# A change to a kernel

A Trainium2 kernel in raw Bass. Each change is traced through the code before it is run; then its result is given, and at the end why.

## The inputs

The reference program's inputs, by name, type and shape:

~~~text
x: float32 [4, 256, 128]
ctx_1024: float32 [4, 256, 128]
fside_1xSxS2_0: float32 [1, 256, 256]
fside_SxS2_0: float32 [256, 256]
mask_Bx1xSxS2_ik1: int32 [4, 1, 256, 256]
mask_BxS2_bk0: bool [4, 256]
g_xattn: float32 [4]
g_ffn: float32 [4]
L0_xattn_adj: float32 [256, 256]
L0_xattn_Wq: float32 [128, 128]
L0_xattn_bq: float32 [128]
L0_xattn_Wk: float32 [128, 128]
L0_xattn_bk: float32 [128]
L0_xattn_Wv: float32 [128, 128]
L0_xattn_bv: float32 [128]
L0_xattn_Wo: float32 [128, 128]
L0_xattn_bo: float32 [128]
L0_ffn_weight: float32 [128, 128]
L0_ffn_bias: float32 [128]
L1_xattn_in_proj_w: float32 [384, 128]
L1_xattn_in_proj_b: float32 [384]
L1_xattn_out_proj_w: float32 [128, 128]
L1_xattn_out_proj_b: float32 [128]
L1_ffn_w_r1: float32 [128, 32]
L1_ffn_b_r1: float32 [32]
L1_ffn_w_r2: float32 [32, 8]
L1_ffn_b_r2: float32 [8]
L1_ffn_w_h1: float32 [128, 32]
L1_ffn_b_h1: float32 [32]
L1_ffn_w_h2: float32 [32, 1]
L1_ffn_b_h2: float32 [1]
L1_ffn_expert_w1: float32 [8, 256, 64]
L1_ffn_expert_b1: float32 [8, 64]
L1_ffn_expert_w2: float32 [8, 64, 384]
L1_ffn_expert_b2: float32 [8, 384]
L1_ffn_w_s1: float32 [256, 64]
L1_ffn_b_s1: float32 [64]
L1_ffn_w_s2: float32 [64, 384]
L1_ffn_b_s2: float32 [384]
L1_ffn_shared_weight: float32 []
L1_ffn_w_f1: float32 [128, 256]
L1_ffn_b_f1: float32 [256]
L1_ffn_w_f2: float32 [256, 128]
L1_ffn_b_f2: float32 [128]
L1_ffn_integration_weight: float32 [128]
L1_ffn_mu: float32 [128]
L2_xattn_Wq: float32 [128, 128]
L2_xattn_bq: float32 [128]
L2_xattn_Wk: float32 [128, 128]
L2_xattn_bk: float32 [128]
L2_xattn_Wv: float32 [128, 128]
L2_xattn_bv: float32 [128]
L2_xattn_Wo: float32 [128, 128]
L2_xattn_bo: float32 [128]
L2_ffn_w_gate: int32 [384, 128]
L2_ffn_w_up: int32 [384, 128]
L2_ffn_w_down: int32 [128, 384]
L3_xattn_Wq: float32 [128, 512]
L3_xattn_Wkv: float32 [128, 1024]
L3_xattn_Wout: float32 [512, 128]
L3_xattn_gm: float32 [128]
L3_xattn_bm: float32 [128]
L3_xattn_gl: float32 [128]
L3_xattn_bl: float32 [128]
L3_ffn_w_gate: float32 [128, 8]
L3_ffn_c_fc: float32 [8, 128, 384]
L3_ffn_c_proj: float32 [8, 192, 128]
~~~

## The kernel

This version passes the check below. Parts that the changes do not touch are left out, as marked.

~~~python
from contextlib import ExitStack
import concourse.bass as bass
from concourse import mybir
P = 128
B, S, D = 4, 256, 128
TOK = B * S
NT = TOK // P
TPB = S // P
NC = TOK // 512
H16, DH = 16, 8
PAD = 32
HG = P // PAD
NG = H16 // HG
PW = NG * P
VW = H16 * DH + PAD - DH
# ... lines 16 to 27 left out
LG = 16
UNITS = 64
# ... lines 30 to 63 left out
    put("we1v", NE * HID1 + HID1)
    put("we2", (NE // 2 + 1) * 3 * D)
    put("be2", (NE + 1) * 3)
    put("wf1", 2 * D)
    put("wf2", 2 * D)
    put("wq3", IN3)
    put("wk3", IN3)
    put("wv3", IN3)
    put("wo3", 4 * D)
    put("wg", NE)
    put("wfc", NE * FF3)
    put("wpj", NE * 2 * D)
    return table, at
COL, NCOL = columns()
EDGES = [0, COL["wk1"][0], COL["wr1"][0], COL["wq3"][0], COL["wg"][0], NCOL]
CI, _at = {}, 0
for _n, _w in [("bk0", 1), ("bk1", 1), ("bk2", 1), ("bq0", 1), ("bq1", 1), ("bq2", 1),
               ("bv0", 4), ("bv1", 4), ("bv2", 4), ("br1", 1),
               ("bh1", 1), ("bh2", 1), ("be1", 5), ("bf1", 2), ("bf2", 1), ("iw", 1), ("mu", 1),
               ("sw", 1), ("gm", 1), ("bm", 1), ("gl", 1), ("bl", 1)]:
    CI[_n] = (_at, _w)
    _at += _w
LAG, PV_T, OTR_T, SEL_T, OUT_T = 3, 8, 9, 13, 27
PT_SLOTS = 7
LATER = [(S, 2 * S), (2 * S, 4 * S)]
REST = TOK - S
HE_AT, HE_N = [0, 9, 15], [9, 6, 6]
# ... lines 91 to 97 stand in the diff
UN = (NE,) + tuple(range(NE))
SP_SLOTS = 13
PAIR1 = ((4,), (0, 6), (0, 2), ())
PAIR2 = ((0, 4, 6), (4,), (0, 4), (2, 6))
ADDS1 = ((0, 1, 2, 3, 4, 6, 7), (2, 3, 0, 4, 5, 6), (0, 2, 4, 5, 6, 7), (0, 1, 2, 3, 4, 5, 6, 7))
ADDS2 = ((0, 2, 3, 4, 6), (0, 1, 2, 3, 4, 6, 7), (0, 2, 3, 4, 6, 7), (0, 1, 2, 4, 5, 6))
def nth(e):
    return UN.index(e) + 1
def program(nc, x_in, ctx_in, ctxT_in, w_in, adj_in, mask_in, pad_in, wint_in, out):
    with ExitStack() as stack:
        def sb(name, shape, dt=F32):
            return stack.enter_context(nc.sbuf_tensor(name, shape, dt))
        def sem(name):
            return stack.enter_context(nc.semaphore(name))
        bank = [stack.enter_context(nc.psum_tensor(f"bank{i}", [P, 512], F32)) for i in range(8)]
        W = sb("W", [P, NCOL])
        X = sb("X", [P, NT, D])
        XN = sb("XN", [P, NT, D])
        XT = sb("XT", [P, TOK])
        CT = sb("CT", [P, TOK])
        ADJ = sb("ADJ", [P, 3, TPB, S])
        PADW = sb("PADW", [P, B * S // 4], I32)
        PADM = PADW[:, :].bitcast(U8).rearrange("p (b k) -> p b k", b=B)
        ADJM = sb("ADJM", [P, B, TPB, S])
        WINT = sb("WINT", [P, 3, HID2], I32)
        ARENA = sb("ARENA", [P, 20480])
        RING = sb("RING", [P, 14, 512])
        small = sb("small", [P, 848])
        NMX = sb("NMX", [P, 2 * UNITS])
        SUMS = sb("SUMS", [P, 2 * UNITS])
        def w(name, a=0, b=None, rows=P, row0=0):
            at, width = COL[name]
            return W[row0:row0 + rows, at + a:at + (width if b is None else b)]
        def col(name, i=0, rows=P):
            at = COL["cols"][0] + CI[name][0] + i
            return W[0:rows, at:at + 1]
        ident = w("ident")
        MASK = ARENA[:, 12288:14336].bitcast(I32).rearrange("p (b q k) -> p b q k", b=B, q=TPB)
        ROWS = w("expert_row").bitcast(BF16)
        GATE = small[:, 0:8]
# ... lines 138 to 143 stand in the diff
        RSTD = small[:, 96:104]
        VE = small[:, 104:112]
        HALF = small[:, 112:120]
        AMAX = small[:, 120:122]
        AMAXR = small[:, 122:124]
        SCL = small[:, 124:126]
        UNS = small[:, 128:129]
        SWC = small[:, 130:131]
        SWI = small[:, 131:132]
        LOG = small[:, 140:204].rearrange("p (t e) -> p t e", t=NT)
        EXPL = small[:, 204:268].rearrange("p (t e) -> p t e", t=NT)
        SEL = small[:, 268:332].rearrange("p (t e) -> p t e", t=NT)
        SELB = small[:, 332:396].rearrange("p (t e) -> p t e", t=NT)
        WT8 = small[:, 396:460].rearrange("p (t e) -> p t e", t=NT)
        DEN = small[:, 468:476]
        RDEN = small[:, 476:484]
        RDEN3 = RDEN.rearrange("p (t o) -> p t o", o=1)
        NML = small[:, 484:492].rearrange("p (t o) -> p t o", o=1)
        IDXF = small[:, 492:508].rearrange("p (t k) -> p t k", t=NT)
        IWH = small[:, 536:537]
        BH2H = small[:, 535:536]
        QS = ARENA[:, 0:8192].bitcast(BF16).rearrange("p (h t) -> p h t", h=H16)
        KS = ARENA[:, 8192:12288].bitcast(BF16).rearrange("p (j t) -> p j t", j=H16 // 2)
        V = ARENA[:, 14336:14336 + NT * VW].rearrange("p (t f) -> p t f", t=NT)
        KFS = [ARENA[:, 15616:15616 + REST], ARENA[:, 15616:15616 + REST], ARENA[:, 12288:12288 + REST]]
        QF = ARENA[:, 16384:16384 + REST]
        KP = ARENA[:, 17152:18304].bitcast(BF16).rearrange("p (w t) -> p w t", w=3)
        QP = ARENA[:, 18304:19456].bitcast(BF16).rearrange("p (w t) -> p w t", w=3)
        Q32 = ARENA[:, 0:8192].rearrange("p (h t) -> p h t", h=H16)
        K32 = ARENA[:, 8192:12288].rearrange("p (j t) -> p j t", j=H16 // 2)
        BOR = small[3 * PAD:P, 720:848]
        ONE_AT = 3 * PAD + DH
        QT3 = ARENA[:, 0:4096].rearrange("p (g t) -> p g t", g=4)
        KT3 = ARENA[:, 4096:12288].rearrange("p (g b k) -> p g b k", g=4, b=B)
        V3 = ARENA[:, 12288:20480].rearrange("p (b t f) -> p b t f", b=B, t=4)
# ... lines 179 to 194 left out
        WBF = small[:, 540:572].bitcast(BF16).rearrange("p (t e) -> p t e", t=NT)
        BE2H = small[:, 508:535]
# ... lines 197 to 211 left out
        def SBANK(n):
            return bank[(0, 1, 7)[n % 3]]
# ... lines 214 to 233 left out
        MX2 = small[:, 460:468].rearrange("p (t o) -> p t o", o=1)
        s_ld = [sem(f"s_ld{i}") for i in range(len(EDGES) - 1)]
        s_ldx = sem("s_ldx")
        s_ldc = sem("s_ldc")
        s_ldcx = sem("s_ldcx")
        s_ldm = sem("s_ldm")
        s_ldw = sem("s_ldw")
        s_out = sem("s_out")
        s_dve = sem("s_dve")
        s_pool = sem("s_pool")
        s_set = sem("s_set")
        s_gate = sem("s_gate")
        s_var = sem("s_var")
        s_rstd = sem("s_rstd")
        s_xn = sem("s_xn")
        s_fa, s_ea = sem("s_fa"), sem("s_ea")
        s_fb, s_eb = sem("s_fb"), sem("s_eb")
        s_fd, s_ed = sem("s_fd"), sem("s_ed")
        s_adjm = sem("s_adjm")
        s_fk, s_ek = sem("s_fk"), sem("s_ek")
        s_kp = sem("s_kp")
        s_bk, s_bkq = sem("s_bk"), sem("s_bkq")
        s_hf, s_he = sem("s_hf"), sem("s_he")
        s_ldm2, s_ldm3 = sem("s_ldm2"), sem("s_ldm3")
        s_qp = sem("s_qp")
        s_kw, s_ks, s_kr = sem("s_kw"), sem("s_ks"), sem("s_kr")
        s_qw = [sem(f"s_qw{k}") for k in range(len(LATER))]
# ... lines 261 to 267 stand in the diff
        s_t = sem("s_t")
        s_te, s_to = sem("s_te"), sem("s_to")
        s_x = sem("s_x")
        s_am, s_amr = sem("s_am"), sem("s_amr")
        s_q8 = sem("s_q8")
        s_log = sem("s_log")
        s_far = sem("s_far")
        s_el = sem("s_el")
        s_wt = sem("s_wt")
        s_sel = sem("s_sel")
        s_f6 = sem("s_f6")
        s_h = [sem(f"s_h{p}") for p in range(4)]
        s_sp = [sem(f"s_sp{p}") for p in range(4)]
        s_gt = [sem(f"s_gt{p}") for p in range(4)]
        s_at = {p: sem(f"s_at{p}") for p in (2, 3)}
        s_rf = [sem(f"s_rf{p}") for p in range(4)]
        s_hl = [sem(f"s_hl{p}") for p in range(4)]
        s_tt = {p: sem(f"s_tt{p}") for p in (2, 3)}
        s_t1 = [sem(f"s_t1{p}") for p in range(4)]
        s_t2 = [sem(f"s_t2{p}") for p in range(4)]
        s_p1 = [sem(f"s_p1{p}") for p in range(4)]
        s_p2 = [sem(f"s_p2{p}") for p in range(4)]
        s_a1 = [sem(f"s_a1{p}") for p in range(4)]
        s_a2 = [sem(f"s_a2{p}") for p in range(4)]
        s_pad = sem("s_pad")
        s_nerr = sem("s_nerr")
        s_xnext = sem("s_xnext")
        s_int = sem("s_int")
# ... lines 296 to 307 left out
        scratch = [nc.dram_tensor(f"scratch{i}", (H16 * 6 * DH, TOK), BF16, kind="Internal").ap() for i in range(6)]
# ... lines 309 to 363 left out
        def half(c):
            return slice(c * 512, (c + 1) * 512)
        @block.sync
        def _(sp):
            sp.dma_start(CT[:, :], ctxT_in).then_inc(s_ldc, 16)
            sp.dma_start(W[:, 0:EDGES[1]], w_in[:, 0:EDGES[1]]).then_inc(s_ld[0], 16)
            sp.dma_start(X[:, :, :], x_in).then_inc(s_ldx, 16)
            sp.dma_start(ADJ[:, 0, :, :], adj_in[:, 0, :, :]).then_inc(s_ldm, 16)
            sp.dma_start(MASK[:, 0, :, :], mask_in[:, 0, :, :]).then_inc(s_ldm, 16)
            sp.dma_start(MASK[:, 1:B, :, :], mask_in[:, 1:B, :, :]).then_inc(s_ldm2, 16)
            sp.dma_start(PADW[:, :], pad_in).then_inc(s_ldm2, 16)
            def write(side, parts, slots, t0, t1, ready, n_ready, written):
                rows = scratch[side].rearrange("(h i d) t -> i h d t", h=H16, i=6)
                for part in range(3):
                    sp.wait_ge(ready, n_ready + part + 1)
                    for i in slots[part]:
                        sp.dma_start(rows[i][:, :, t0:t1], parts[:, part, t0 - S:t1 - S]).then_inc(written, 16)
            def read(side, dst, t0, t1, written, n_written, done):
                sp.wait_ge(written, n_written)
                rows = scratch[side].rearrange("(j e r) t -> e r j t", e=2, r=6 * DH)
                for e in range(2):
                    sp.dma_start(dst(e)[:, :, t0:t1], rows[e][:, :, t0:t1]).then_inc(done, 16)
            def write_keys(a):
                write(a, KP, ((0, 1, 2), (3, 4), (5,)), S, TOK, s_kp, 3 * a, s_kw)
            def read_keys(a):
                read(a, lambda e: KS[64 * e:64 * e + 48, :, :], S, 2 * S, s_kw, 96 * (a + 1), s_ks)
            def queries(a):
                for k, (t0, t1) in enumerate(LATER):
                    write(3 + a, QP, ((0, 3, 5), (1, 4), (2,)), t0, t1, s_qp, 3 * (len(LATER) * a + k), s_qw[k])
                    read(3 + a, lambda e: QS[64 * e:64 * e + 48, e::2, :], t0, t1, s_qw[k], 96 * (a + 1), s_qs[k])
                    if k == 0:
                        read(a, lambda e: KS[64 * e:64 * e + 48, :, :], 2 * S, TOK, s_kw, 96 * (a + 1), s_kr)
            write_keys(0)
            sp.wait_ge(s_zero, 1)
            read_keys(0)
            queries(0)
            sp.dma_start(ADJ[:, 1:3, :, :], adj_in[:, 1:3, :, :]).then_inc(s_ldm3, 16)
            for i in range(1, 5):
                sp.dma_start(W[:, EDGES[i]:EDGES[i + 1]], w_in[:, EDGES[i]:EDGES[i + 1]]).then_inc(s_ld[i], 16)
            sp.dma_start(WINT[:, :, :], wint_in).then_inc(s_ldw, 16)
            write_keys(1)
            sp.wait_ge(s_s, UNITS)
            read_keys(1)
            queries(1)
            write_keys(2)
            sp.wait_ge(s_zero, 2)
            read_keys(2)
            queries(2)
            sp.wait_ge(s_fa, PV_AT[2] + UNITS // 4)
            sp.dma_start(CX, ctx_in).then_inc(s_ldcx, 16)
            for c in range(NC):
                sp.wait_ge(s_x, c + 1)
                sp.dma_start(out[:, 4 * c:4 * c + 4, :], X[:, 4 * c:4 * c + 4, :]).then_inc(s_out, 16)
            sp.wait_ge(s_out, 16 * NC)
        @block.gpsimd
        def _(pool):
            n_link, n_ln = [0], [0]
            def link(ins):
                n_link[0] += 1
                ins.then_inc(s_pool, 1)
                pool.wait_ge(s_pool, n_link[0])
            def root(a=0, b=NT):
                n_ln[0] += 1
                pool.wait_ge(s_var, n_ln[0])
                nc.gpsimd.tensor_tensor(RSTD[:, a:b], VE[:, a:b], HALF[:, a:b], ALU.pow).then_inc(s_rstd, 1)
            def roots():
                root(0, TPB)
                root(TPB, NT)
            def masks(a, b0, b1):
                if a > 0:
                    pool.wait_ge(s_ldm3, 16)
                if a == 2:
                    pool.wait_ge(s_set, 3)
                for b in range(b0, b1):
                    if a == 0:
                        pool.wait_ge(s_set, 3 + b)
                    else:
                        pool.wait_ge(s_max, 2 * UNITS * (a - 1) + 32 * (b + 1))
                    for q in range(TPB):
                        if a == 0:
                            i = b * TPB + q
                            link(nc.gpsimd.tensor_scalar(ADJM[:, b, q, :], ADJM[:, b, q, :], NANQ[:, i:i + 1], None,
                                                         ALU.add))
                        elif a == 2:
                            link(nc.gpsimd.tensor_scalar(ADJM[:, b, q, :], PADM[:, b, :], -BIG, NANB[:, b:b + 1],
                                                         ALU.mult, ALU.add))
                        else:
                            link(nc.gpsimd.tensor_scalar(ADJM[:, b, q, :], PADM[:, b, :], -BIG, None, ALU.mult))
                        nc.gpsimd.tensor_tensor(ADJM[:, b, q, :], ADJM[:, b, q, :], ADJ[:, a, q, :],
                                                ALU.add).then_inc(s_adjm, 1)
            def clear_queries(h0, h1):
                link(nc.gpsimd.memset(Q32[:, h0:h1, P:4 * P], 0.0))
            def clear_keys():
                link(nc.gpsimd.memset(K32[:, :, P:4 * P], 0.0))
# ... lines 458 to 463 stand in the diff
                    pool.wait_ge(done, n + 1)
                    link(nc.gpsimd.tensor_tensor(src, src, parts[:, 0, :], ALU.subtract))
                if second:
                    nc.gpsimd.tensor_copy(parts[:, 1, :], src).then_inc(done, 1)
                    pool.wait_ge(done, n + 2)
                    nc.gpsimd.tensor_tensor(parts[:, 2, :], src, parts[:, 1, :], ALU.subtract).then_inc(done, 1)
            def key_parts(a, first=True, second=True):
                pool.wait_ge(s_ek, (6, 10, 12)[a])
                pool.wait_ge(s_kw, 96 * a)
                three_parts(KFS[a], KP, s_kp, 3 * a, first, second)
            def query_parts(a):
                for k, (t0, t1) in enumerate(LATER):
                    pool.wait_ge(s_he, HE_AT[a] + 3 + k)
                    pool.wait_ge(s_qw[k], 96 * a)
                    cut = slice(t0 - S, t1 - S)
# ... lines 479 to 484 stand in the diff
            pool.wait_ge(s_adjm, TPB)
# ... lines 486 to 496 stand in the diff
            nc.gpsimd.partition_all_reduce(AMAXR[:, 0:1], AMAX[:, 0:1], P,
                                           bass.bass_isa.ReduceOp.max).then_inc(s_amr, 1)
            roots()
            pool.wait_ge(s_xn, 3 * NT)
            key_parts(1)
# ... lines 502 to 508 stand in the diff
            pool.wait_ge(s_kp, 9)
            nc.gpsimd.memset(RH[32:33, :], 1.0).then_inc(s_pad, 1)
            pool.wait_ge(s_pad, 1)
            masks(2, 3, B)
            def add1(p, e):
                h, k = half(p % NC), ADDS1[p].index(e)
                acc = VEL if p < NC else BACC
                if e in PAIR1[p]:
                    pool.wait_ge(s_p1[p], PAIR1[p].index(e) + 1)
                else:
                    pool.wait_ge(s_t1[p], nth(e))
                if k >= 1:
                    pool.wait_ge(s_a1[p], k)
                nc.gpsimd.tensor_tensor(acc[:, h], SP_OF(p, NE) if k == 0 else acc[:, h], SP_OF(p, e),
                                        ALU.add).then_inc(s_a1[p], 1)
            def add2(p, e):
                h, k = half(p % NC), ADDS2[p].index(e)
                if e in PAIR2[p]:
                    pool.wait_ge(s_p2[p], PAIR2[p].index(e) + 1)
                else:
                    pool.wait_ge(s_t2[p], nth(e))
                if k >= 1:
                    pool.wait_ge(s_a2[p], k)
                nc.gpsimd.tensor_tensor(GACC[:, h], AT_OF(NE) if k == 0 else GACC[:, h], AT_OF(e),
                                        ALU.add).then_inc(s_a2[p], 1)
            add1(0, 0)
# ... lines 535 to 554 left out
            add2(1, 4)
            add2(1, 6)
            add1(1, 6)
            add2(1, 7)
            add1(2, 0)
            add2(2, 0)
            add2(2, 2)
            add2(2, 3)
            add1(2, 2)
            add1(2, 4)
            add1(2, 5)
            add2(2, 4)
            add2(2, 6)
            add2(2, 7)
            add2(3, 0)
            add2(3, 1)
            add1(2, 6)
            add1(2, 7)
            add1(3, 0)
            add1(3, 1)
            add2(3, 2)
            add2(3, 4)
            add2(3, 5)
            add1(3, 2)
            add1(3, 3)
            add1(3, 4)
            add1(3, 5)
            add1(3, 6)
            add1(3, 7)
            add2(3, 6)
            pool.wait_ge(s_xnext, 2 * NC)
            clear_queries(10, H16)
            pool.wait_ge(s_int, 2 * NC)
            roots()
            pool.wait_ge(s_xn, 5 * NT)
            clear_keys()
# ... lines 591 to 596 stand in the diff
            root(0, FAST)
            root(FAST, NT)
            for _ in range(3):
                root()
            root(0, FAST)
            root(FAST, NT)
        @block.scalar
        def _(act):
            ra, rb, rk, rd, rh = rings()
            def empty_xt(cuts=[(0, 512), (512, 1024)]):
                for a, b in cuts:
                    nc.scalar.activation(XT[:, a:b], ra.take(act)[:, 0:b - a], ACT.Copy).then_inc(s_ea, 1)
            def keys(a):
                for t0, t1 in KEY_CUTS:
                    nc.scalar.activation(KFS[a][:, t0 - S:t1 - S], rk.take(act)[:, 0:t1 - t0], ACT.Identity,
                                         bias=col(f"bk{a}")).then_inc(s_ek, 1)
            def first_keys(a, g0, g1):
                for g in range(g0, g1):
                    nc.scalar.activation(K32[:, 2 * g:2 * g + 2, 0:P],
                                         rk.take(act)[:, 0:S].rearrange("p (k c) -> p k c", k=2), ACT.Identity,
                                         bias=BKQ[:, g, a:a + 1]).then_inc(s_ek, 1)
            def first_queries(a, g0, g1, ring, done):
                for g in range(g0, g1):
                    nc.scalar.activation(Q32[:, 2 * g:2 * g + 2, 0:P],
                                         ring.take(act)[:, 0:S].rearrange("p (k c) -> p k c", k=2), ACT.Identity,
                                         bias=BKQ[:, g, 3 + a:4 + a], scale=float(DH) ** -0.5).then_inc(done, 1)
            def later_xt():
                for t0, t1 in LATER:
                    nc.scalar.activation(XT[:, t0:t1], rh.take(act)[:, 0:t1 - t0], ACT.Copy).then_inc(s_he, 1)
            def later_queries(a):
                for t0, t1 in LATER:
                    nc.scalar.activation(QF[:, t0 - S:t1 - S], rh.take(act)[:, 0:t1 - t0], ACT.Identity,
                                         bias=BQS[:, a:a + 1], scale=float(DH) ** -0.5).then_inc(s_he, 1)
# ... lines 630 to 638 left out
            def latents():
                for G in range(LG + 2):
                    if G < LG:
                        for j in range(4):
# ... lines 643 to 646 left out
                            nc.scalar.activation(LP_OF(u), bank[j][:, :], ACT.Exp, bias=NMX[:, u:u + 1],
                                                 accum_out=SUMS[:, u:u + 1]).then_inc(l_exp, 1)
# ... lines 649 to 654 left out
                    if 1 <= G < LG + 1:
# ... lines 656 to 664 left out
            def attention(a):
                three = a == 3
                base = UNITS * a
# ... lines 668 to 709 left out
                for t in range(UNITS + OTR_T):
                    if t < UNITS:
                        n = base + t
# ... lines 713 to 720 left out
                        act.wait_ge(s_max, 2 * n + 2)
                        if n >= 4:
                            act.wait_ge(s_t, n - 3)
                        for q in range(2):
                            nc.scalar.activation(P_OF(n)[:, q * S:(q + 1) * S], S_OF(n)[:, q, :], ACT.Exp,
                                                 bias=NMX[:, 2 * t + q:2 * t + q + 1], scale=-1.0,
                                                 accum_out=SUMS[:, 2 * t + q:2 * t + q + 1]
                                                 ).then_inc(s_exp, 1)
                    u = t - LAG
                    if 0 <= u < UNITS and u % 4 == 2:
                        n = base + u
# ... lines 732 to 735 left out
                    if t >= OTR_T and (t - OTR_T) % 4 == 0 and (t - OTR_T) // 4 < UNITS // 4:
                        g = (t - OTR_T) // 4
                        G = base // 4 + g
# ... lines 739 to 856 left out
            act.wait_ge(s_int, 2 * NC)
# ... lines 858 to 885 left out
        def _(pe):
# ... lines 887 to 895 left out
            def turn(src, t0=0, t1=NT, ring=ra, full=s_fa):
                for t in range(t0, t1):
                    if (t - t0) % 4 == 0:
                        bk = ring.fill(pe)
                    pe.wait_ge(s_xn, NT * n_xn[0] + t + 1)
# ... lines 901 to 909 left out
            def biases():
                at = COL["cols"][0] + CI["bk0"][0]
                for h in range(H16):
                    g, j = h // HG, h % HG
                    mm = nc.tensor.matmul(bank[5][PAD * j:PAD * j + PAD, 6 * g:6 * g + 6],
                                          w("ident", DH * h, DH * h + PAD), W[:, at:at + 6], start=True, stop=True)
                mm.then_inc(s_bk, 1)
            def heads(out, name, g, rhs):
                for j in range(HG):
                    f = DH * (HG * g + j)
# ... lines 920 to 925 left out
            def first_keys(a, g0, g1):
                for g in range(g0, g1):
                    heads(rk.fill(pe)[:, 0:S], f"wk{a}", g, CT[:, 0:S]).then_inc(s_fk, 1)
            def first_queries(a, g0, g1, ring, full):
                for g in range(g0, g1):
# ... lines 931 to 950 left out
            def latents():
                for G in range(LG + 2):
                    if G < LG:
# ... lines 954 to 960 left out
                    if G >= 2:
# ... lines 962 to 975 left out
                        for j in range(4):
                            r, q = 64 * (j % 2), S + j // 2 * P
                            mm = nc.tensor.matmul(bank[7][r:r + 64, q:q + P],
                                                  SUMS[:, 4 * H + j:4 * H + j + 1].to_broadcast([P, 64]),
                                                  ident, start=True, stop=True)
                        mm.then_inc(l_pv, 1)
                    if 1 <= G < LG + 1:
# ... lines 983 to 993 left out
                    if G == LG + 1:
# ... lines 995 to 1003 left out
            def attention(a):
                three = a == 3
                base = UNITS * a
# ... lines 1007 to 1039 left out
                for t in range(UNITS + SEL_T):
                    if t < UNITS:
                        n = base + t
                        b, j, g = t // 16, t % 4, t // 4 % 4
                        h = 4 * g + j
                    if t < UNITS and b == 0 and t % 2 == 0:
                        if j == 0 and g < 2:
                            pe.wait_ge(s_ek, rk.n - 1 + g)
                        elif j == 0:
                            pe.wait_ge(s_he, HE_AT[a] + HE_N[a] - 3 + g)
                        if n >= 2:
                            pe.wait_ge(s_max, 2 * n - 2)
                        for q in range(2):
                            for i in range(2):
                                r = slice(PAD * (j + i), PAD * (j + i) + DH)
                                mm = nc.tensor.matmul(
                                    SBANK(n + i)[:, q * S:(q + 1) * S].rearrange("p (k c) -> p k c", k=2),
                                    Q32[r, 2 * g + q, 0:P], K32[r, 2 * g:2 * g + 2, 0:P], start=True, stop=True)
                                if q == 1:
                                    mm.then_inc(s_s, 1)
                    if t == 1:
                        for t0, t1 in LATER:
                            turn(XN, t0 // P, t1 // P, rh, s_hf)
                    if t == 3:
                        later_queries(a)
                    if t == 4 and a == 0:
                        values(0, 0, NC, rh, s_hf)
                    if t == 4 and a == 0:
                        out_row(a, rh, s_hf)
                    if t == 5:
                        first_queries(a, 2, NG, rh, s_hf)
                    if t < UNITS and b > 0:
                        pe.wait_ge(s_max, 2 * n - 4)
                        bk = SBANK(n)
                        if t == 16:
                            pe.wait_ge(s_ks, 32 * (a + 1))
                        if t == 32:
                            pe.wait_ge(s_kr, 32 * (a + 1))
                        if t % 16 == 0:
                            pe.wait_ge(s_qs[min(b - 1, 1)], 32 * (a + 1))
                        for q in range(2):
                            mm = nc.tensor.matmul(bk[:, q * S:(q + 1) * S],
                                                  QS[:, h, b * S + q * P:b * S + (q + 1) * P],
                                                  KS[:, h // 2, b * S:(b + 1) * S], start=True, stop=True)
                        mm.then_inc(s_s, 1)
                    u = t - LAG
                    if 0 <= u < UNITS:
                        n = base + u
                        if u == 0:
                            pe.wait_ge(s_ek, rk.n)
                        pe.wait_ge(s_exp, 2 * n + 2)
                        if n >= 3:
                            m = n - 3
                            if m % 4 == 2:
                                pe.wait_ge(s_te, m // 4 + 1)
                            else:
                                pe.wait_ge(s_to, m // 4 * 3 + min(m % 4 + 1, 3))
                        bk = TBANK(n)
                        for kt in range(2):
                            for q in range(2):
                                o = kt * S + q * P
                                i = q * S + kt * P
                                mm = nc.tensor.transpose(bk[:, o:o + P], P_OF(n)[:, i:i + P], ident)
                        mm.then_inc(s_t, 1)
                    k = t - PV_T
                    if k >= 0 and k % 4 <= 1 and k // 4 < UNITS // 4:
                        G, part = k // 4, k % 4
                        GG = base // 4 + G
                        b, g = G // 4, G % 4
                        if part == 0:
                            pe.wait_ge(s_te, GG + 1)
                            pe.wait_ge(s_to, 3 * GG + 3)
                            if G == 0:
                                pe.wait_ge(s_he, rh.n)
                                pe.wait_ge(s_zero, 1 if a < 2 else 2)
                            pv = la.fill(pe)
                        for j in range(4):
                            f = DH * (4 * g + j)
                            mm = nc.tensor.matmul(pv[PAD * j:PAD * j + PAD, 0:S],
                                                  V[:, 2 * b + part, f:f + PAD],
                                                  PT_OF(base + 4 * G + j)[:, part * S:(part + 1) * S],
                                                  start=(part == 0), stop=(part == 1))
                        if part == 1:
                            mm.then_inc(s_fa, 1)
                            otr_at[G] = ra.n + la.n
                    for G in range(UNITS // 4):
                        if t != sel_t(G):
                            continue
                        if G == LG - 1:
                            pe.wait_ge(s_max, 2 * (base + UNITS))
                            bk = bank[1]
                            lb.n += 1
# ... lines 1132 to 1138 stand in the diff
                            mm = nc.tensor.matmul(bk[PAD * h:PAD * h + PAD, qt * P:(qt + 1) * P],
                                                  SUMS[:, i:i + 1].to_broadcast([P, PAD]),
                                                  ident, start=True, stop=True)
                        mm.then_inc(s_fb, 1)
                    if t >= OUT_T and (t - OUT_T) % 16 < TPB and (t - OUT_T) // 16 < B - 1:
                        q = (t - OUT_T) % 16
                        if q == 0:
                            pe.wait_ge(s_eb, rb.n + lb.n)
                            if t == OUT_T:
                                pe.wait_ge(s_wo, a + 1)
                            ob = lb.fill(pe)
                        for g in range(4):
                            mm = nc.tensor.matmul(ob[:, q * D:(q + 1) * D], OTN[:, g, q * P:(q + 1) * P],
                                                  w(f"wo{a}", g * P, (g + 1) * P), start=(g == 0), stop=(g == 3))
                        if q == TPB - 1:
                            mm.then_inc(s_fb, 1)
                    if t == UNITS + PV_T - 2:
                        pe.wait_ge(s_eb, rb.n + lb.n - 1)
                        for q in range(TPB):
                            o = bank[(0, 7)[q]][:, 0:D]
                            for g in range(3):
                                nc.tensor.matmul(o, OTNL[:, g, q * P:(q + 1) * P],
                                                 w(f"wo{a}", g * P, (g + 1) * P), start=(g == 0), stop=False)
                        pe.wait_ge(s_eb, rb.n + lb.n)
                        for q in range(TPB):
                            mm = nc.tensor.matmul(bank[(0, 7)[q]][:, 0:D], OTNL[:, 3, q * P:(q + 1) * P],
                                                  w(f"wo{a}", 3 * P, 4 * P), start=False, stop=True)
# ... lines 1166 to 1171 left out
                pe.wait_ge(s_max, 2 * (base + UNITS))
# ... lines 1173 to 1222 left out
            def hidden(p, js):
                it, c = divmod(p, NC)
                if it == 1:
                    pe.wait_ge(s_int, c + 1)
# ... lines 1227 to 1248 left out
            def refine(p):
                pe.wait_ge(s_xnext, p + 1)
# ... lines 1251 to 1341 left out
            for c in range(NC):
# ... lines 1343 to 1346 left out
                pe.wait_ge(s_int, NC + c + 1)
# ... lines 1348 to 1403 left out
                nc.tensor.matmul(bk[:, 0:NT * NE], w("before"), chosen, start=True, stop=False)
# ... lines 1405 to 1438 left out
            pe.wait_ge(l_x, 2 * B)
# ... lines 1440 to 1460 left out
        def _(dve):
# ... lines 1462 to 1468 left out
            def link(ins):
                chain(ins)
                settle()
# ... lines 1472 to 1479 left out
            def normalise(src, dst, a, b, last=True):
                n_ln[0] += 1
                dve.wait_ge(s_rstd, n_ln[0])
                for t in range(a, b):
                    ins = nc.vector.tensor_scalar(dst[:, t, :], src[:, t, :], MV[:, t, 0:1], RSTD[:, t:t + 1],
                                                  ALU.subtract, ALU.mult)
                    if last:
                        ins.then_inc(s_xn, 1)
# ... lines 1488 to 1499 left out
            def mask_terms(b0, b1, done):
                n = slice(TPB * b0, TPB * b1)
# ... lines 1502 to 1522 left out
            def latents():
                for G in range(LG + 2):
                    if G < LG:
# ... lines 1526 to 1531 left out
                    for j in (0, 2):
                        if 0 <= E < LG:
# ... lines 1534 to 1547 left out
                    if G < LG:
                        dve.wait_ge(l_exp, 4 * G + 4)
                        nc.vector.reciprocal(SUMS[:, 4 * G:4 * G + 4], SUMS[:, 4 * G:4 * G + 4]).then_inc(l_rs, 1)
                    if G == LG - 2:
                        dve.wait_ge(l_x, FAST)
                        statistics(X, 0, FAST)
                    if G == LG:
# ... lines 1555 to 1560 left out
                dve.wait_ge(l_x, 2 * B)
# ... lines 1562 to 1564 left out
            def attention(a):
                three = a == 3
                base = UNITS * a
# ... lines 1568 to 1578 left out
                    latents()
                    return
                la, lb = loop_rings(ra, rb)
                for t in range(UNITS + SEL_T):
                    if t < UNITS:
                        n = base + t
                        b = t // 16
                        if a == 0 and t == 3:
                            pad_terms()
                        if a == 0 and t == W8_T:
                            nc.vector.tensor_reduce(AMAX[:, 1:2], w("w8"), AX.X, ALU.max,
                                                    apply_absolute_value=True).then_inc(s_am, 1)
                        if a == 0 and t in MASK_T:
                            more_masks(MASK_T[t])
                        dve.wait_ge(s_adjm, (a * B + b + 1) * TPB)
                        if n >= 3:
                            dve.wait_ge(s_exp, 2 * n - 4)
                        dve.wait_ge(s_s, n + 1)
                        for q in range(2):
                            nc.vector.tensor_tensor_reduce(
                                out=S_OF(n)[:, q, :], in0=SBANK(n)[:, q * S:(q + 1) * S],
                                in1=ADJM[:, b, q, :], scale=-1.0, scalar=BIG, op0=ALU.add, op1=ALU.min,
                                accum_out=NMX[:, 2 * t + q:2 * t + q + 1]).then_inc(s_max, 1)
                    u = t - LAG
                    if 0 <= u < UNITS and u % 4 != 2:
                        n = base + u
                        dve.wait_ge(s_t, n + 1)
# ... lines 1606 to 1612 stand in the diff
                    for G in range(UNITS // 4):
                        if t != sel_t(G):
                            continue
                        GG = base // 4 + G
                        if G == LG - 1:
                            statistics(X, 0, FAST)
                        src = lb.take(dve)
                        dst = OTN
                        if G >= LG - 4:
                            dst = OTNL
                        if G == LG - 1:
                            src = bank[1]
                            dve.wait_ge(s_ea, PV_AT[a] + LG)
                        nc.vector.tensor_tensor(dst[:, G % 4, :], OTR[:, GG % 2, :], src[:, 0:S],
                                                ALU.mult).then_inc(s_eb, 1)
                    if t == WO_T:
                        if a == 0:
                            dve.wait_ge(s_he, HE_AT[0] + HE_N[0] - 2)
                        else:
                            dve.wait_ge(s_ea, PV_AT[a] - 1)
                        rows = w(f"wo{a}", 3 * P, 4 * P, rows=PAD, row0=3 * PAD)
                        nc.vector.scalar_tensor_tensor(rows, BOR, w("ident", ONE_AT, ONE_AT + 1, rows=PAD,
                                                                    row0=3 * PAD), rows, ALU.mult,
                                                       ALU.add).then_inc(s_wo, 1)
                    if t > OUT_T and (t - OUT_T) % 16 == TPB - 1 and (t - OUT_T) // 16 < B - 1:
                        b = (t - OUT_T) // 16
                        src = lb.take(dve)
# ... lines 1640 to 1643 left out
                    if t == UNITS + PV_T - 2:
# ... lines 1645 to 1684 left out
            nc.vector.tensor_scalar(BQS, W[:, at:at + 3], float(DH) ** -0.5, None, ALU.mult).then_inc(s_bkq, 1)
# ... lines 1686 to 1688 left out
            nc.vector.tensor_scalar(BKQ[:, :, 3:6], src[:, :, 3:6], float(DH) ** -0.5, None,
# ... lines 1690 to 1693 left out
            dve.wait_ge(s_xn, n_xn[0])
# ... lines 1695 to 1758 left out
            def first(p, es):
                for e in es:
                    sp = SP_OF(p, e)
                    if e < NE:
                        wgt = rw.take(dve)
                        dve.wait_ge(s_sp[p], nth(e))
                        nc.vector.tensor_tensor(sp, sp, wgt[:, :], ALU.mult).then_inc(s_t1[p], 1)
                    else:
                        dve.wait_ge(s_sp[p], nth(e))
                        nc.vector.tensor_scalar(sp, sp, SWC, None, ALU.mult).then_inc(s_t1[p], 1)
# ... lines 1769 to 1809 left out
            def x_next(p):
# ... lines 1811 to 1823 left out
                nc.vector.scalar_tensor_tensor(GACC[:, h], GACC[:, h], DT / 2, cur[:, h],
                                               ALU.mult, ALU.add).then_inc(s_xnext, 1)
            def integrate(p):
# ... lines 1827 to 1829 left out
                dve.wait_ge(s_xnext, p + 1)
# ... lines 1831 to 1833 left out
                nc.vector.scalar_tensor_tensor(INT1[:, h], NERR[:, h], IWH, cur[:, h], ALU.mult,
                                               ALU.add).then_inc(s_int, 1)
                if it == 0:
                    dve.wait_ge(s_int, p + 1)
# ... lines 1838 to 1976 left out
            def weighted(e):
                if e >= 3:
                    dve.wait_ge(s_pj, e - 2)
                for c in range(NC):
                    wgt = rb.take(dve)
                    r = slice(F2 * c, F2 * c + F2)
# ... lines 1983 to 2003 left out
def counts():
    group = UNITS // 4
# ... lines 2006 to 2017 left out
_att = UNITS // 4 + B
RB_AT = [0, _att + NC, 2 * _att + NC + 1 + 2 * NC, 3 * _att + NC + 1 + 2 * NC + NT]
OUT_AT = [[RB_AT[a] + g + 1 + len([b for b in range(B) if OUT_T + 16 * b < SEL_T + 4 * g]) for g in range(16)]
# ... lines 2021 to 2025 left out
def pack(inputs):
# ... lines 2027 to 2052 left out
    def spread(a):
        a = a.reshape(H16, DH, -1)
        out = np.zeros((H16, PAD, a.shape[2]), np.float32)
        out[:, 0:DH] = a
        return out.reshape(H16 * PAD, -1)
    for a, (wq, bq, wk, bk, wv, bv, wo, bo) in enumerate(att):
# ... lines 2059 to 2111 left out
def kernel(**inputs):
# ... lines 2113 to 2120 left out
    words = np.ascontiguousarray(get("mask_BxS2_bk0")).reshape(1, B * S).view(np.int32)
    pad = np.ascontiguousarray(np.broadcast_to(words, (P, B * S // 4)))
    wint = np.stack([get("L2_ffn_w_gate").T, get("L2_ffn_w_up").T,
                     get("L2_ffn_w_down").T.reshape(3, P, D).transpose(1, 0, 2).reshape(P, HID2)], axis=1)
    arrays = {
# ... lines 2126 to 2130 left out
        "mask": np.ascontiguousarray(get("mask_Bx1xSxS2_ik1").reshape(B, TPB, P, S).transpose(2, 0, 1, 3)),
# ... lines 2132 to 2141 left out
    return np.ascontiguousarray(y.transpose(1, 0, 2)).reshape(B, S, D)
~~~

## The check

Each version is built for the chip and then run in the instruction-level simulator with its race detector on. The run must end, and the outputs must be finite and agree with the reference within bounds. A version can fail by a data race, a semaphore race, a deadlock, NaN or inf, wrong values, a read of memory that it has not written, or a refusal by the build. The simulator fills memory that was never written with NaN and refuses most reads of bytes that still belong to an earlier tile.

## Change 1, to the kernel above

~~~diff
--- before.py
+++ after.py
@@ -91,7 +91,8 @@
 WO_T = 12
 MASK_T = {5: 1, 20: 2, 36: 3}
 FAST = 6
-W8_T = 24
+W8_T = 8
+EARLY_G = 4
 def sel_t(g):
     return SEL_T + 4 * g if g < LG - 2 else UNITS + LAG
 KEY_CUTS = [(S, S + 512), (S + 512, TOK)]
@@ -138,6 +139,7 @@
         BQS = small[:, 8:11]
         BKQ = small[:, 576:600].rearrange("p (g i) -> p g i", g=4)
         WARM = small[:, 600:601]
+        MINUS = small[:, 608:616]
         NANQ, NANB = small[:, 20:28], small[:, 28:32]
         STAT = small[:, 32:80].rearrange("p (t s) -> p t s", t=NT)
         MV = small[:, 80:96].rearrange("p (t s) -> p t s", t=NT)
@@ -261,7 +263,7 @@
         s_qs = [sem(f"s_qs{k}") for k in range(len(LATER))]
         s_zero = sem("s_zero")
         s_wo = sem("s_wo")
-        s_rs = sem("s_rs")
+        s_rs, s_rp = sem("s_rs"), sem("s_rp")
         s_s = sem("s_s")
         s_max = sem("s_max")
         s_exp = sem("s_exp")
@@ -458,6 +460,11 @@
             def clear_pads():
                 link(nc.gpsimd.memset(V[:, :, D:VW], 0.0))
                 nc.gpsimd.memset(V[:, :, D:D + 1], 1.0).then_inc(s_zero, 1)
+            def reciprocals(a, g0, g1):
+                for G in range(g0, g1):
+                    pool.wait_ge(s_exp, 2 * (UNITS * a + 4 * G + 4))
+                    nc.gpsimd.tensor_tensor(SUMS[:, 8 * G:8 * G + 8], SUMS[:, 8 * G:8 * G + 8], MINUS,
+                                            ALU.pow).then_inc(s_rp, 1)
             def three_parts(src, parts, done, n, first=True, second=True):
                 if first:
                     nc.gpsimd.tensor_copy(parts[:, 0, :], src).then_inc(done, 1)
@@ -479,6 +486,7 @@
                     three_parts(QF[:, cut], QP[:, :, cut], s_qp, 3 * (len(LATER) * a + k))
             clear_queries(0, H16)
             clear_keys()
+            link(nc.gpsimd.memset(MINUS, -1.0))
             clear_pads()
             pool.wait_ge(s_set, 1)
             roots()
@@ -486,11 +494,20 @@
             pool.wait_ge(s_xn, NT)
             key_parts(0)
             query_parts(0)
-            masks(0, 1, B)
+            masks(0, 1, 2)
             pool.wait_ge(s_am, 1)
             nc.gpsimd.partition_all_reduce(AMAXR[:, 1:2], AMAX[:, 1:2], P,
                                            bass.bass_isa.ReduceOp.max).then_inc(s_amr, 1)
-            masks(1, 0, 3)
+            masks(0, 2, 3)
+            reciprocals(0, EARLY_G, 8)
+            masks(1, 0, 1)
+            reciprocals(0, 8, 9)
+            masks(0, 3, B)
+            reciprocals(0, 9, 12)
+            masks(1, 1, 2)
+            reciprocals(0, 12, 14)
+            masks(1, 2, 3)
+            reciprocals(0, 14, LG)
             root(0, FAST)
             root(FAST, NT)
             pool.wait_ge(s_am, 2)
@@ -502,7 +519,13 @@
             query_parts(1)
             masks(1, 3, B)
             key_parts(2)
-            masks(2, 0, 3)
+            reciprocals(1, EARLY_G, 8)
+            masks(2, 0, 1)
+            reciprocals(1, 8, 12)
+            masks(2, 1, 2)
+            reciprocals(1, 12, 14)
+            masks(2, 2, 3)
+            reciprocals(1, 14, LG)
             root(0, FAST)
             root(FAST, NT)
             pool.wait_ge(s_ea, XT_AT[2])
@@ -591,6 +614,7 @@
             clear_queries(0, 10)
             clear_pads()
             query_parts(2)
+            reciprocals(2, EARLY_G, LG)
             pool.wait_ge(s_ldw, 16)
             pool.wait_ge(s_s, 3 * UNITS)
             nc.gpsimd.tensor_scalar(WINF, WINT[:, :, :], 1.0 / 127.0, None, ALU.mult).then_inc(s_win, 1)
@@ -1132,7 +1156,10 @@
                         else:
                             bk = lb.fill(pe)
                             pe.wait_ge(s_ea, otr_at[G])
-                        pe.wait_ge(s_rs, base // 4 + G + 1)
+                        if G < EARLY_G:
+                            pe.wait_ge(s_rs, EARLY_G * a + G + 1)
+                        else:
+                            pe.wait_ge(s_rp, (LG - EARLY_G) * a + G - EARLY_G + 1)
                         for j in range(8):
                             h, qt = j % HG, j // HG
                             i = 8 * G + 2 * h + qt
@@ -1606,7 +1633,7 @@
                         if u >= PT_SLOTS:
                             dve.wait_ge(s_fa, PV_AT[a] + (u - PT_SLOTS) // 4 + 1)
                         nc.vector.tensor_copy(PT_OF(n), TBANK(n)[:, :]).then_inc(s_to, 1)
-                    if t >= 6 and (t - 6) % 4 == 0 and (t - 6) // 4 < UNITS // 4:
+                    if t >= 6 and (t - 6) % 4 == 0 and (t - 6) // 4 < EARLY_G:
                         G = (t - 6) // 4
                         dve.wait_ge(s_exp, 2 * (base + 4 * G + 4))
                         nc.vector.reciprocal(SUMS[:, 8 * G:8 * G + 8], SUMS[:, 8 * G:8 * G + 8]).then_inc(s_rs, 1)
~~~

### Trace

1. Hunks in order.
 - `W8_T` 24 to 8; new `EARLY_G = 4`.
 - `MINUS = small[:, 608:616]`, 8 fp32 columns.
 - New semaphore `s_rp`.
 - New `reciprocals(a, g0, g1)` on Pool: waits `s_exp`, raises 8 columns of `SUMS` to the power `MINUS`, increments `s_rp`.
 - A memset of `MINUS` to -1.0 inside `link`.
 - Phase 0 on Pool: `masks(0, 1, B)` and `masks(1, 0, 3)` are split and interleaved with reciprocals; touches `ADJM` and `s_adjm`.
 - Phase 1 on Pool: `masks(2, 0, 3)` is split with reciprocals.
 - Phase 2 on Pool: `reciprocals(2, EARLY_G, LG)` after `query_parts(2)`.
 - PE: `s_rs` for G < 4, else `s_rp`.
 - DVE: its reciprocal only for G < 4.

2. `W8_T = 8`. DVE now makes the `s_am` increment at t = 8, b = 0. Pool's `pool.wait_ge(s_am, 1)` follows `masks(0, 1, 2)`. That mask call waits `s_set` at 3 + 1 = 4, and `MASK_T` sends block 1 to `more_masks` at t = 5. Does t = 8 need anything from Pool after the wait? At t = 8 DVE waits `s_adjm` for `(0*4+0+1)*2 = 2`, the block 0 count, and Pool itself waited for `TPB` = 2 before this point without having called `masks` for block 0. No cycle here. Whether `w("w8")` has landed by t = 8 depends on left-out lines (an `s_ld` wait and the column table), so nothing is concluded from it.

3. `MINUS`. Columns 608:616 clear `WARM` at 600:601, `BKQ` at 576:600 and `BOR` at 720:848 among the printed names. The memset is followed by `pool.wait_ge(s_pool, ...)` through `link`, so all Q7 cores have finished it before any `reciprocals` read. The power op has the same SBUF fp32 form as `RSTD`'s `ALU.pow`; no PSUM operand is involved.

4. The reciprocal counts. PE in phase a waits `s_rs` at `4a+G+1`; DVE makes 4 per phase, so G = 3, a = 0 waits 4, and a = 1, G = 0 waits 5. For `s_rp`, PE waits `12a+G-3`; Pool makes 12 per phase: G = 4 waits 1, G = 15 waits 12, and a = 1, G = 4 waits 13. Counts agree. The in-place write waits `s_exp` at `2*(64a+4G+4)`, the total once units 4G to 4G+3 have both halves accumulated: G = 4 gives 40, units 0 to 19. The producers are ordered before the power op.

5. Could Pool's phase 0 order deadlock? `masks(0, 2, 3)` waits `s_set` 5, given at DVE t = 20; PE's first `s_rp` wait is at t = 13+16 = 29, later. `reciprocals(0, 4, 8)` needs at most exp of unit 31, which needs block 1 masks (done) and PE up to t = 31, which passes t = 29 once G = 4 is done. `masks(1, 0, 1)` waits `s_ldm3`, which SP issues after `queries(0)`; its `s_qp` inputs come from Pool's earlier `query_parts(0)`, and its `s_max` 32 means units 0 to 15. `reciprocals(0, 8, 9)` waits 72, unit 35, block 2, done. `masks(0, 3, B)` waits `s_set` 6, given at t = 36. G = 11 needs unit 47, still block 2. No cycle found.

6. The interleaved masks share one counter. Does `s_adjm` still say which block is ready? DVE waits `(a * B + b + 1) * TPB`, so it assumes the order (0,0), (0,1), (0,2), (0,3), (1,0), and so on. The new Pool order gives:
 - (0,0): 2, made before Pool's wait on `TPB`
 - (0,1): 4
 - (0,2): 6
 - (1,0): 8
 - (0,3): 10
 - (1,1): 12
 - (1,2): 14
 - (1,3): 16

 At a = 0, t = 48, b = 3, DVE waits for `(0+3+1)*2 = 8`. That is reached by `masks(1, 0, 1)`, which wrote `ADJM[:, 0]`. The block it then reads, `ADJM[:, 3, q, :]` as `in1`, is still to be rewritten by `masks(0, 3, B)`, first with `NANQ`, then with `ADJ[:, 0, q, :]`.

7. Does some other path order `masks(0, 3, B)` before DVE's read at t = 48? Candidates:
 - PE's `s_rp` waits. `reciprocals(0, 9, 12)` follows the masks, so G = 9 would carry the order, at `s_rp` 6. But `sel_t(9) = 13+36 = 49`. PE's scores for unit 48, with their `s_s` increment, come at t = 48, before that wait. At t = 45 G = 8 waits `s_rp` 5, made by `reciprocals(0, 8, 9)`, before the masks.
 - DVE's own waits at t = 48: `s_exp` at `2*48-4 = 92`, units through 45, and `s_s` 49. ACT's printed exp waits are `s_max` and `s_t`, neither raised by Pool.
 - `s_set` 6 runs from DVE to Pool, the wrong direction.
 - Inside DVE's t = 47 trip nothing waits on Pool beyond `s_adjm` 6.

 Units 49 onward may gain the order from PE's t = 49 wait only by way of later increments; unit 48 does not. So Pool's writes of `ADJM[:, 3]` and DVE's reads of it at unit 48 have no order. Pool may well be finished in time, since t = 36 to 48 is twelve trips, but that is only timing.

8. Is it instead a semaphore race? The increments of `s_adjm` past 2 are Pool's, in Pool's program sequence, and value 8 is always met by the (1,0) pair. The wait has a definite meaning, merely the wrong one. The fault is in the memory.

9. Remaining places. Phase 1: `masks(1, 3, B)` brings 16 before `masks(2, 0, 1)`, and phase 2 blocks follow in order, so later totals agree; a = 1, b = 0 waits 10, which now covers (0,3) and (1,0). Its `reciprocals(1, 4, 8)` sits behind `key_parts(2)`, whose `s_ek` 12 depends on ACT lines left out; not guessed at. Phase 2: `query_parts(2)` waits `s_he` from PE's t = 3 work, ahead of t = 29, so no cycle shows.

10. Weighing. The reciprocal handoff to Pool is consistent, and the deadlock checks on printed lines close. The reordered masks break the positional meaning of `s_adjm`: at a = 0, t = 48, DVE is released by block 0 of the next layer while block 3 of this layer may still be being written. The race exists on every schedule as missing order, met in phase 0 before any output; wrong values would need the unlucky timing. The forecast is a data race on `ADJM[:, 3]` between Pool and DVE.

Verdict before the run: it fails with a data race (chance of passing: 4 in 100).

### Result

The version failed with a data race.

~~~text
RaceCondition: Single-core race (core 0)
READ(ADJM) without proper synchronization with prior op WRITE(ADJM) which is Pool instruction #46, but this READ is only synchronized with Pool instructions through #44.
Prior Instruction I-274 :  PL TensorTensor wait:S[s_pool]>=14 out=[dt.float32@ADJM_set+1536:[[2048, 128], [1, 256]]] in=[dt.float32@ADJM_set+1536:[[2048, 128], [1, 256]], dt.float32@ADJ_set:[[1536, 128], [1, 256]]] op=AluOpType.add  update:S[s_adjm]++1
Current Instruction I-8081 : DVE TENSOR_TENSOR_REDUCE_ADD_MIN wait:S[s_s]>=49 out=[dt.float32@RING_set:[[7168, 128], [1, 256]], dt.float32@NMX_set+96:[[128, 128], [1, 1]]] in=[dt.float32@bank0_set:[[512, 128], [1, 256]], dt.float32@ADJM_set+1536:[[2048, 128], [1, 256]], 300000000000000000000000000000000000000, -1] isa_opcode=174 verify=True op_name=TENSOR_TENSOR_REDUCE_ADD_MIN rd1_en=True subdim=0 shape=CustomDveShape.TTSS imm2=0.0 row=1 perf_max=0 stateful=False 
~~~

## Trying a fix

Step 6 found it: `ADJM_set+1536` is block 3, q = 0, `NMX_set+96` and DVE's `s_s` 49 are unit 48, and Pool's #46 is the `ADJ` add of `masks(0, 3, B)`. A repair must restore block order in `s_adjm`; exchanging two calls does so without touching waits.

~~~diff
--- before.py
+++ after.py
@@ -501,7 +501,7 @@
             masks(0, 2, 3)
             reciprocals(0, EARLY_G, 8)
+            masks(0, 3, B)
+            reciprocals(0, 8, 9)
             masks(1, 0, 1)
-            reciprocals(0, 8, 9)
-            masks(0, 3, B)
             reciprocals(0, 9, 12)
             masks(1, 1, 2)
~~~

Counts 7 and 8 now belong to block 3 of layer 0, and 9 and 10 to block 0 of layer 1, as DVE assumes. The new risk is a cycle: `masks(0, 3, B)` waits for `s_set` 6 from t = 36, but PE needs `s_rp` 5 only at t = 45, and 1 to 4 come earlier. Likely sound; the `s_ek` wait of `key_parts(2)` ahead of phase 1's reciprocals remains the main unknown. Chance of passing: 80 in 100.

The patched version passed the check.

The pass confirms that `s_adjm` 8 again stands for block 3 of layer 0, and that no wait of the three phases blocks this order; the patched version was not run on a chip. The patch cures the fault and keeps the split reciprocals. Restoring the block order was not the only possible repair: with change 1's order of calls, a DVE wait for `s_adjm` 10 at block 3 of layer 0 would also order that read, though that was not run. It gives up some freedom: G = 8's reciprocal now stands behind block 3's masks. That `s_set` 6 comes at t = 36 rests on left-out lines of `more_masks`.

## Why change 1 failed

A count that several blocks share names a block only by its position, so, where no other path orders the read, the producer has to finish the block that is read before the count can reach the consumer's threshold. DVE's `(a * B + b + 1) * TPB` numbers all of layer 0 before layer 1. Before the change, `masks(0, 1, B)` ahead of `masks(1, 0, 3)` kept that order.

The Trainium skill's architecture overview says that engines run in parallel and that unsynchronised access to the same memory is a real hazard. A chip could therefore read half-built masks.

The trace in hindsight. Steps 6 and 7 decided it: the running count, and the search for another ordering path, which fails at unit 48.

One slip, in step 7: "Units 49 onward may gain the order from PE's t = 49 wait". Within trip t = 49 the scores and their `s_s` increment precede the `sel_t` loop, so unit 49 lacks that order too. Through `s_s` it begins at unit 50.

The failing run got past the early Pool waits to unit 48. The patched version ran to its end, which bears out step 9's view that phase 2 closes no cycle, and shows that the wait in `key_parts(2)` ahead of phase 1's reciprocals, which step 9 left open, is met. It also passed with `W8_T = 8`, which step 2 left open because the load of `w("w8")` rests on left-out lines.

The times that step 5 gives for `s_set` and the maker of block 0's count in phase 0 still rest on left-out lines.

To carry over. When a change reorders a producer's calls that share one cumulative semaphore, list the running count after each call and check that no consumer's threshold can be reached before the block which that consumer reads is finished, unless another path orders the read.
